# A change to a kernel

A Trainium2 kernel in raw Bass. Each change is traced through the code before it is run; then its result is given, and at the end why.

## The inputs

From the reference program:

~~~python
kernel_name = 'mk_seq_preln_d2_jaxref_r8_4b84d8'
~~~

The reference program's inputs, by name, type and shape:

~~~text
L0_attn_in_features: float32 [16, 256, 128]
L0_attn_Wq: float32 [128, 128]
L0_attn_Wk: float32 [128, 128]
L0_attn_Wv: float32 [128, 128]
L0_attn_Wo: float32 [128, 128]
L0_ffn_router_w: float32 [128, 8]
L0_ffn_router_b: float32 [8]
L0_ffn_w1: float32 [8, 128, 512]
L0_ffn_b1: float32 [8, 512]
L0_ffn_w2: float32 [8, 512, 128]
L0_ffn_b2: float32 [8, 128]
L1_attn_wq: float32 [64, 128]
L1_attn_wk: float32 [64, 128]
L1_attn_wv: float32 [64, 128]
L1_attn_wo: float32 [128, 64]
L1_ffn_w_gate: float32 [128, 8]
L1_ffn_b_gate: float32 [8]
L1_ffn_W1: float32 [8, 128, 512]
L1_ffn_b1: float32 [8, 512]
L1_ffn_W2: float32 [8, 512, 128]
L1_ffn_b2: float32 [8, 128]
~~~

## The kernel

This version passes the check below. Parts that the changes do not touch are left out, as marked.

~~~python
import concourse.bass as bass
from concourse import mybir
from concourse.alu_op_type import AluOpType as ALU
from contextlib import ExitStack
F32 = mybir.dt.float32
BF16 = mybir.dt.bfloat16
I32 = mybir.dt.int32
ACT = mybir.ActivationFunctionType
AX = mybir.AxisListType
P = 128
NSEQ, S, D = 16, 256, 128
TPS = S // P
NT = NSEQ * TPS
# ... lines 14 to 17 left out
E = 8
# ... lines 19 to 30 left out
def norm_scales(nc, t, n, start=0):
    with ExitStack() as ctx:
        step, var_ready, std_ready = t["norm_step"], t["norm_var_ready"], t["norm_std_ready"]
        block = ctx.enter_context(nc.Block(no_gpsimd_drain=True))
        stats, mean, rstd, tmp = t["stats"][:, start:NT, :], t["mean"][:, start:NT], t["rstd"][:, start:NT], t["ntmp"][:, :, start:NT]
        me, m2e, mo, m2o = stats[:, :, 1], stats[:, :, 2], stats[:, :, 4], stats[:, :, 5]
        @block.vector
        def _(dve):
            nc.vector.tensor_tensor(mean, me, mo, ALU.add)
            nc.vector.tensor_tensor(tmp[:, 0, :], me, mo, ALU.subtract)
            nc.vector.tensor_tensor(tmp[:, 1, :], m2e, m2o, ALU.add).then_inc(step, 1)
# ... lines 42 to 46 left out
            nc.vector.scalar_tensor_tensor(out=tmp[:, 3, :], in0=tmp[:, 1, :], scalar=1.0 / D, in1=tmp[:, 2, :],
                                           op0=ALU.mult, op1=ALU.add).then_inc(var_ready, 1)
# ... lines 49 to 57 left out
def scatter_rows(nc, t, scattered, k, i):
    nc.gpsimd.indirect_dma_start(out=t["queue0"], out_offset=bass.IndirectOffsetOnAxis(ap=t["rseats"][:, k, i:i + 1], axis=0),
                                 in_=t["rxr"][:, i, k, :], in_offset=None).then_inc(scattered, 16)
def causal_attention(nc, t, dram, scratch):
    NU = 12
    NB = 4
# ... lines 64 to 67 left out
    with ExitStack() as ctx:
        def sb(name, shape, dt):
            return ctx.enter_context(nc.sbuf_tensor(name, shape, dt))
        def sem(name):
            return ctx.enter_context(nc.semaphore(name))
        xn = sb("xn", [P, TPS, D], F32)
        xnT = [sb(f"xnT{i}", [D, S], F32) for i in range(NB)]
# ... lines 75 to 89 left out
        rxr, rseats, top, filled, cst = t["rxr"], t["rseats"], t["top"], t["filled"], t["cst"]
# ... lines 91 to 94 left out
        ident, identb = t["ident"], t["identb"]
# ... lines 96 to 111 left out
        o_done, rcp_ready, on_ready = sem("o_done"), sem("rcp_ready"), sem("on_ready")
        onT_done, onT_ready, out_done, x_added = sem("onT_done"), sem("onT_ready"), sem("out_done"), sem("x_added")
# ... lines 114 to 118 left out
        stats, ntmp = t["stats"], t["ntmp"]
# ... lines 120 to 151 left out
        def run(eng, body, prologue, tail):
            prologue()
            for b in range(NSEQ):
                body(b, b % NB, s1=b + LEAD < NSEQ, s2=b + 1 < NSEQ, s4=b > 0)
            tail(NSEQ - 1, (NSEQ - 1) % NB)
        @block.tensor
        def _(pe):
            def transpose_x(c, r, normed):
# ... lines 160 to 167 left out
                for s in range(TPS):
                    last = nc.tensor.transpose(mix_ps[:, bank_of(c), s * P:(s + 1) * P], xn[:, s, :], ident[:])
                last.then_inc(xnT_done, 1)
            def turn_rows(b, g, h, pair):
# ... lines 172 to 178 left out
                if bank == 1:
                    pe.wait_ge(resid_ready, min(b + LEAD, NSEQ))
                for k in range(2):
                    last = nc.tensor.transpose(mix_ps[:, bank, S + k * P:S + (k + 1) * P], rxr[:, i + k, 0, 0:D], ident[:])
# ... lines 183 to 194 left out
            def rank(g):
# ... lines 196 to 198 left out
                nc.tensor.matmul(out.rearrange("p j e -> p (j e)"), t["before"][:], rpick[:, 0:J + 1, :].rearrange("p j e -> p (j e)"),
                                 start=True, stop=False, skip_group_check=True)
                for j in range(J):
                    last = nc.tensor.matmul(out[:, j + 1:J + 1, :], t["onesb"][:],
                                            rpick[:, j:j + 1, :].to_broadcast([P, J - j, E]), start=False, stop=(j == J - 1),
                                            skip_group_check=True)
                last.then_inc(r_ranked, 1)
            def project_qk(c, r):
# ... lines 207 to 212 left out
                nc.tensor.matmul(mix_ps[:, bank_of(c), 0:S], t["wq0"][:], xnT[r][:], start=True, stop=True)
                nc.tensor.matmul(mix_ps[:, bank_of(c), S:2 * S], t["wk0"][:], xnT[r][:], start=True, stop=True).then_inc(qk_done, 1)
            def project_v(c, r, normed, projected):
# ... lines 216 to 223 left out
                for s in range(TPS):
                    last = nc.tensor.matmul(mix_ps[:, v_bank(c), s * P:(s + 1) * P], xnT[r][:, s * P:(s + 1) * P],
                                            t["wv0"][:], start=True, stop=True)
                last.then_inc(v_done, 1)
            def unit(c, r, k):
# ... lines 229 to 237 left out
                nc.tensor.matmul(bank[:, :, keys - P:keys], identb[:], t["mask_qk"][:, 0:n, :],
                                 start=True, stop=False, skip_group_check=True)
                for j in range(n):
                    last = nc.tensor.matmul(bank[:, j, :], qst[r][0:KS, h0 + j, s * P:(s + 1) * P],
                                            kst[r][0:KS, h0 + j, 0:keys], start=False, stop=True, skip_group_check=True)
# ... lines 243 to 269 left out
            def values(c, r, u):
# ... lines 271 to 276 left out
                for j in range(4):
                    nc.tensor.matmul(av_ps[32 * j:32 * j + 32, col:col + S], vaug[r % 2][:, 0, head_of(u, j), :], pT[u][:, j * S:(j + 1) * S],
                                     start=(u % 2 == 0), stop=False, tile_position=(0, 32 * j), skip_group_check=True)
                for j in range(4):
                    last = nc.tensor.matmul(av_ps[32 * j:32 * j + 32, col + P:col + S], vaug[r % 2][:, 1, head_of(u, j), :],
                                            pT[u][:, 4 * S + j * P:4 * S + (j + 1) * P], start=False, stop=(u % 2 == 1),
                                            tile_position=(0, 32 * j), skip_group_check=True)
                last.then_inc(av_done, 1)
            def transpose_o(c, r):
                pe.wait_ge(oT_ready, c + 1)
                if counts(c):
                    pe.wait_ge(x_added, c)
                pe.wait_ge(v_ready, t_v(c) * 2)
                for s in range(TPS):
                    for u in range(NQ // 2):
                        last = nc.tensor.transpose(mix_ps[:, s, u * P:(u + 1) * P], oT[r % 2][:, u, s * P:(s + 1) * P], ident[:])
                last.then_inc(o_done, 1)
            def t_v(c):
                return c + 2 if not isinstance(c, int) else min(c + 2, NSEQ)
            def transpose_on(c):
                pe.wait_ge(on_ready, 2 * (c + 1))
                for s in range(TPS):
                    last = nc.tensor.transpose(mix_ps[:, 0, s * P:(s + 1) * P], on[:, s, :], ident[:])
# ... lines 300 to 320 left out
            def body(b, r, s1=True, s2=True, s4=True):
                before, after, later = (r - 1) % NB, (r + 1) % NB, (r + LEAD) % NB
                projected = b + LEAD + 1 if s1 else NSEQ
# ... lines 324 to 380 left out
        def _(act):
            def copy_xT(c, r):
# ... lines 383 to 387 left out
                nc.scalar.copy(xnT[r][:], mix_ps[:, bank_of(c), 0:S]).then_inc(xnT_ready, 1)
            def first_part(c, r):
# ... lines 390 to 392 left out
                nc.scalar.copy(parts[r % 2][:, :, 0, :], mix_ps[:, bank_of(c), :].rearrange("p (w s) -> p w s", w=2)).then_inc(part1_ready, 1)
            def copy_mT(c, r):
# ... lines 395 to 397 left out
                nc.scalar.copy(mT[:], max_ps[:, 0, :].bitcast(BF16)[0:NPART * H, 0:S]).then_inc(mT_ready, 1)
# ... lines 399 to 404 left out
            def take_oT(c, r):
                act.wait_ge(av_done, NQ * (c + 1))
                nc.scalar.copy(oT[r % 2][:].rearrange("p u s -> p (u s)"), av_ps[:]).then_inc(oT_ready, 1)
            def copy_onT(c):
# ... lines 409 to 411 left out
                nc.scalar.copy(onT[:], mix_ps[:, 0, 0:S]).then_inc(onT_ready, 1)
# ... lines 413 to 417 left out
            def take_rows(g, h, pair):
# ... lines 419 to 425 left out
                nc.scalar.copy(rxrT[h][:, 2 * pair * P:(2 * pair + 2) * P], mix_ps[:, 1 - pair, S:2 * S]).then_inc(r_xrT_ready, 1)
            def second_rows(g, h):
                first, n = half(g, h)
                act.wait_ge(r_xr_ready, first + n)
                nc.scalar.copy(rxr[:, first:first + n, 1, 0:D], rxr[:, first:first + n, 0, 0:D]).then_inc(r_both_ready, 1)
            def take_v(c, r):
# ... lines 432 to 435 left out
                for i in range(2):
                    nc.scalar.copy(pairs[:, :, i, (DH + 1) * i:(DH + 1) * i + DH],
# ... lines 438 to 497 left out
        def _(dve):
            def token_stats(first, end, closes):
                for i in range(first, end):
                    last = nc.vector.bn_stats(stats[:, i, :], x[:, i, :])
                if closes:
                    last.then_inc(scaling, 1)
            def scales(n, first, end):
                ts = slice(first, end)
                me, m2e, mo, m2o = stats[:, ts, 1], stats[:, ts, 2], stats[:, ts, 4], stats[:, ts, 5]
                dve.wait_ge(scaling, 4 * n - 3)
                nc.vector.tensor_tensor(mean[:, ts], me, mo, ALU.add)
                nc.vector.tensor_tensor(ntmp[:, 0, ts], me, mo, ALU.subtract)
                nc.vector.tensor_tensor(ntmp[:, 1, ts], m2e, m2o, ALU.add).then_inc(scaling, 1)
# ... lines 511 to 515 left out
                nc.vector.scalar_tensor_tensor(out=ntmp[:, 3, ts], in0=ntmp[:, 1, ts], scalar=1.0 / D, in1=ntmp[:, 2, ts],
                                               op0=ALU.mult, op1=ALU.add).then_inc(var_ready, 1)
# ... lines 518 to 558 left out
            def normalise_o(c):
                dve.wait_ge(o_done, c + 1)
# ... lines 561 to 571 left out
            def add_x(c):
                dve.wait_ge(out_done, c + 1)
                xs = x[:, bass.ds(c * TPS, TPS), :].rearrange("p s d -> p (s d)")
                nc.vector.tensor_tensor(xs, mix_ps[:, 0, S:2 * S], xs, ALU.add).then_inc(x_added, 1)
                dve.wait_ge(x_added, c + 1)
                for s in range(TPS):
                    last = nc.vector.bn_stats(t["stats"][:, bass.ds(c * TPS + s, 1), :], x[:, bass.ds(c * TPS + s, 1), :])
                last.then_inc(stats_done, 1)
            done = [0]
            def link(ins):
                done[0] += 1
                ins.then_inc(r_step, 1)
                dve.wait_ge(r_step, done[0])
            def route_scales(g):
                first, n = ROUTED[g]
                ts = slice(first, first + n)
                me, m2e, mo, m2o = stats[:, ts, 1], stats[:, ts, 2], stats[:, ts, 4], stats[:, ts, 5]
                dve.wait_ge(stats_done, (first + n) // TPS)
                dve.wait_ge(xn_ready, (first + n) // TPS)
                nc.vector.tensor_tensor(mean[:, ts], me, mo, ALU.add)
                nc.vector.tensor_tensor(ntmp[:, 0, ts], me, mo, ALU.subtract)
                link(nc.vector.tensor_tensor(ntmp[:, 1, ts], m2e, m2o, ALU.add))
# ... lines 594 to 596 left out
                nc.vector.scalar_tensor_tensor(out=ntmp[:, 3, ts], in0=ntmp[:, 1, ts], scalar=1.0 / D, in1=ntmp[:, 2, ts],
                                               op0=ALU.mult, op1=ALU.add).then_inc(r_var_ready, 1)
# ... lines 599 to 602 left out
            def route_rows(g, lo, hi):
                first, n = ROUTED[g]
                for i in range(first + lo, first + min(hi, n)):
                    nc.vector.tensor_scalar(rxr[:, i, 0, 0:D], x[:, i, :], mean[:, i:i + 1], rstd[:, i:i + 1],
# ... lines 607 to 609 left out
            def take_logits(g, h):
                first, n = half(g, h)
                dve.wait_ge(r_lg_done, 2 * g + h + 1)
                nc.vector.tensor_tensor(rlg[:, 4 * h:4 * h + n, :], mix_ps[:, 0, 0:n * E].rearrange("p (t e) -> p t e", e=E),
                                        t["br0"][:].unsqueeze(1).to_broadcast([P, n, E]), ALU.add).then_inc(r_lg_read, 1)
# ... lines 615 to 629 left out
            def second_top(g):
                first, n = ROUTED[g]
                link(nc.vector.scalar_tensor_tensor(out=rl2[:, 0:n, :], in0=rpick[:, 0:n, :], scalar=MASKED, in1=rlg[:, 0:n, :],
                                                    op0=ALU.mult, op1=ALU.add))
# ... lines 634 to 640 left out
            def take_ranks(g):
# ... lines 642 to 644 left out
                link(nc.vector.tensor_tensor(rplace[:, 0:J, :], ranks[:, 0:J, :], filled[:].unsqueeze(1).to_broadcast([P, J, E]), ALU.add))
                nc.vector.tensor_tensor(filled[:], ranks[:, J, :], filled[:], ALU.add).then_inc(r_rank_read, 1)
# ... lines 647 to 654 left out
            def prologue():
# ... lines 656 to 678 left out
                nc.vector.tensor_copy(t["before"][:], t["tri"][:, 0:P])
                nc.vector.tensor_copy(t["onesb"][:], t["tri"][:, P:2 * P])
                nc.vector.tensor_copy(rxr[:, :, :, D:D + 1].bitcast(I32).rearrange("p t k a -> p t (k a)"), t["ids"][:])
# ... lines 682 to 687 left out
            def body(b, r, s1=True, s2=True, s4=True):
# ... lines 689 to 736 left out
                if s4:
                    add_x(b - 1)
            def tail(b, r):
                seat(len(ROUTED) - 1)
                normalise_o(b)
                add_x(b)
            run(dve, body, prologue, tail)
        @block.gpsimd
        def _(pool):
# ... lines 746 to 749 left out
            def drop_future(c, u):
                pool.wait_ge(probs_ready, c * NQ + u + 1)
                nc.gpsimd.tensor_tensor(turn[:, u:u + 1], t["eps"][:], t["eps"][:], ALU.add)
# ... lines 753 to 767 left out
            def prologue():
                nc.gpsimd.memset(ones_row[:], 1.0).then_inc(ones_ready, 1)
                nc.gpsimd.memset(ident[:], 0.0).then_inc(blank, 1)
# ... lines 771 to 773 left out
                for name in ("ident", "identb"):
# ... lines 775 to 856 left out
def tables(nc, dve, t, slots, b, link, counted):
    NTL = n_tiles(slots)
    cst, filled, tidx, pads = t["cst"], t["filled"], t["tidx"], t["pads"]
    tcmp, tl, ends, past, here, ef, first, row, left, padf = b
# ... lines 861 to 870 left out
    link(nc.vector.tensor_tensor_scan(ends[:], t["tri"][:, P:P + E], tl[:], 0.0, ALU.mult, ALU.add))
# ... lines 872 to 882 left out
    link(nc.vector.scalar_tensor_tensor(out=row[:], in0=ef[:], scalar=float(REGION), in1=row[:], op0=ALU.mult, op1=ALU.add))
# ... lines 884 to 897 left out
def route(nc, t, slots, w, dram, start, GT, NG):
# ... lines 899 to 903 left out
    with ExitStack() as ctx:
# ... lines 905 to 908 left out
        def sem(name):
            return ctx.enter_context(nc.semaphore(name))
        xr = [t["rxr"][:, start + i * GT:start + (i + 1) * GT, :, :] for i in range(NG)]
# ... lines 912 to 936 left out
        def _(dve):
            done = [0]
            def link(ins):
                done[0] += 1
                ins.then_inc(step, 1)
                dve.wait_ge(step, done[0])
# ... lines 943 to 954 left out
            def choose(g):
                ts, at = slice(g * GT, (g + 1) * GT), slice(start + g * GT, start + (g + 1) * GT)
                dve.wait_ge(lg_done, g + 1)
                ins = nc.vector.tensor_tensor(lg[:, ts, :], lg_ps[g % 2][:], t[f"br{w}"][:].unsqueeze(1).to_broadcast([P, GT, E]), ALU.add)
# ... lines 959 to 963 left out
                if slots == 2:
                    link(last)
                    link(nc.vector.scalar_tensor_tensor(out=l2[:], in0=pick[:, 0:GT, :], scalar=MASKED, in1=lg[:, ts, :],
                                                        op0=ALU.mult, op1=ALU.add))
                    last = pick_first(l2[:], top[:, 1, at], 1)
                last.then_inc(picked, 1)
            def seat(g):
                ts = slice(start + g * GT, start + (g + 1) * GT)
                dve.wait_ge(ranked, g + 1)
                link(nc.vector.tensor_tensor(place[:], rank_ps[:, 0:J, :], filled[:].unsqueeze(1).to_broadcast([P, J, E]), ALU.add))
                link(nc.vector.tensor_tensor(place[:], place[:], pick[:, 0:J, :], ALU.mult))
                nc.vector.tensor_tensor(filled[:], rank_ps[:, J, :], filled[:], ALU.add).then_inc(rank_read, 1)
# ... lines 976 to 995 left out
            if slots == 2:
                link(nc.vector.tensor_scalar(gtmp[:, 2, :], gtmp[:, 1, :], 1.0, None, ALU.add))
# ... lines 998 to 1003 left out
        def _(act):
            for g in range(NG):
                for h in range(2):
# ... lines 1007 to 1010 left out
                    nc.scalar.copy(xrT[h][:, 0:rows], xT_ps[h][:, 0:rows]).then_inc(xT_ready, 1)
                if slots == 2:
                    act.wait_ge(xr_ready, GT * (g + 1))
                    nc.scalar.copy(xr[g][:, :, 1, 0:D], xr[g][:, :, 0, 0:D]).then_inc(both_ready, 1)
# ... lines 1015 to 1021 left out
        def _(pe):
            def logits(g):
                for h in range(2):
# ... lines 1025 to 1028 left out
                    for k in range(cuts[h + 1] - cuts[h]):
                        last = nc.tensor.transpose(xT_ps[h][:, k * P:(k + 1) * P], xr[g][:, cuts[h] + k, 0, 0:D], t["ident"][:])
# ... lines 1031 to 1039 left out
            def rank(g):
# ... lines 1041 to 1044 left out
                nc.tensor.matmul(rank_ps[:].rearrange("p j e -> p (j e)"), t["before"][:], pick[:].rearrange("p j e -> p (j e)"),
                                 start=True, stop=False, skip_group_check=True)
                for j in range(J):
                    last = nc.tensor.matmul(rank_ps[:, j + 1:J + 1, :], t["onesb"][:],
                                            pick[:, j:j + 1, :].to_broadcast([P, J - j, E]), start=False, stop=(j == J - 1),
                                            skip_group_check=True)
# ... lines 1051 to 1070 left out
def experts(nc, t, slots, w, ys):
    W = (w + 1) * (D + 1)
    NI, pads, tidx, queue = n_tiles(slots) // 2, t["pads"], t["tidx"], t[f"queue{w}"]
    ident, wpack = t["ident"], t[f"wpack{w}"]
    with ExitStack() as ctx:
# ... lines 1076 to 1079 left out
        def sem(name):
            return ctx.enter_context(nc.semaphore(name))
        xt, xT, hT, yt = sb("xt", [P, 2, W], 4), sb("xT", [P, 2 * RT]), sb("hT", [P, 2, FC, RT]), t["yt"]
# ... lines 1083 to 1146 left out
        def _(dve):
# ... lines 1148 to 1161 left out
            def take_y(i, r):
# ... lines 1163 to 1166 left out
                ins = nc.vector.tensor_tensor(yt[par][:], y_ps[par][:, 0:2 * RT].rearrange("p (s d) -> p s d", d=D), wb[r][:, :, PK:PK + D],
                                              ALU.add)
                if not w:
                    ins.then_inc(y_ready, 1)
                else:
                    ins.then_inc(biased, 1)
                    dve.wait_ge(biased, i + 1)
                    for s in range(2):
                        last = nc.vector.scalar_tensor_tensor(out=yt[par][:, s, :], in0=yt[par][:, s, :], scalar=xt[r][:, s, W - 1:W],
                                                              in1=xt[r][:, s, D + 1:W - 1], op0=ALU.mult, op1=ALU.add)
# ... lines 1177 to 1189 left out
        def _(act):
            def take_xT(i, par):
# ... lines 1192 to 1194 left out
                nc.scalar.copy(xT[par][:], xT_ps[:, 0:2 * RT]).then_inc(xT_ready, 1)
# ... lines 1196 to 1214 left out
        def _(pe):
            def transpose_in(i, r):
# ... lines 1217 to 1219 left out
                for s in range(2):
                    last = nc.tensor.transpose(xT_ps[:, s * P:(s + 1) * P], xt[r][:, s, 0:D], ident[:])
# ... lines 1222 to 1230 left out
                        last = nc.tensor.matmul(h_ps[par][:, s, c * RT:(c + 1) * RT], wb[r][:, s, c * P:(c + 1) * P],
                                                xT[par][:, s * RT:(s + 1) * RT], start=True, stop=True)
                    last.then_inc(h_done, 1)
            def second(i, r):
                par = r % 2
                if counts(i - 1):
                    pe.wait_ge(y_ready, i - 1)
                for s in range(2):
                    pe.wait_ge(hT_ready, i * 2 + s + 1)
                    for c in range(FC):
                        last = nc.tensor.matmul(y_ps[par][:, s * D:(s + 1) * D], hT[par][:, s, c, :],
                                                wb[r][:, s, FF + FC + c * D:FF + FC + (c + 1) * D], start=(c == 0), stop=(c == FC - 1))
                last.then_inc(y_done, 1)
            transpose_in(0, 0)
            def body(i, r):
                first = isinstance(i, int) and i == 0
                if first:
                    hidden(i, r)
                if has(i + 1):
                    transpose_in(i + 1, (r + 1) % 4)
                if has(i) and not first:
                    hidden(i, r)
                if has(i - 1):
                    second(i - 1, (r - 1) % 4)
            run(pe, body)
def wait_results(sp, t, slots, w):
    for par in range(2):
        sp.wait_ge(t[f"y_stored{w}"][par], 16 * (n_tiles(slots) // 2))
DL = 64
SCALED = ((0, 2), (2, 4), (6, 4), (10, 3), (13, 3))
LATER = ((0, 8), (8, 8), (16, 8), (24, 4), (28, 4))
PIECES = ((0, 2), (2, 2), (4, 4), (8, 4), (12, 4), (16, 4), (20, 4), (24, 8))
def bridge(nc, t, dram, ys):
    AHEAD, WEIGHED, LAG, LAST = 6, 9, 3, 4
    W = D + E
    x, mean, rstd, stats, ntmp, ident = t["x"], t["mean"], t["rstd"], t["stats"], t["ntmp"], t["ident"]
    gates, top, filled, cst = t["gates"], t["top"], t["filled"], t["cst"]
    rxr, rseats, scattered, loaded = t["rxr"], t["rseats"], t["scattered"], t["loaded"]
    ys_v = ys.rearrange("(k t p) d -> k p t d", k=2, p=P)
    o = E + NTHR + n_tiles(2)
    region = cst[:, o:o + E]
    with ExitStack() as ctx:
        def sb(name, shape, dt=F32):
            return ctx.enter_context(nc.sbuf_tensor(f"{name}_1", shape, dt))
        def ps(name):
            return ctx.enter_context(nc.psum_tensor(f"{name}_1", [P, 512], F32))
        def sem(name):
            return ctx.enter_context(nc.semaphore(f"{name}_1"))
        back = sb("back", [P, 2, NT, D])
        AT, B, BT, centre, wrc = sb("AT", [D, D]), sb("B", [D, W]), sb("BT", [D, D]), sb("centre", [D, D]), sb("wrc", [D, E])
        xn = [sb(f"xn{i}", [P, TPS, D]) for i in range(2)]
        xnT = [sb(f"xnT{i}", [D, S]) for i in range(2)]
        g_sb, t1 = [sb(f"g{i}", [D, D]) for i in range(2)], [sb(f"t1{i}", [D, D]) for i in range(2)]
        m_sb = [sb(f"m{i}", [D, W + E]) for i in range(2)]
        shift, turn = sb("shift", [P, NT]), sb("turn", [P, 2 * len(LATER)])
        terms, lg, gexp, gsum = sb("terms", [P, NT, 2 * E]), sb("lg", [P, NT, E]), sb("gexp", [P, 8, E]), sb("gsum", [P, 8])
        cand, cmax = sb("cand", [P, 8, E]), sb("cmax", [P, 8])
        pick, place, posf = sb("pick", [P, 9, E], BF16), sb("place", [P, 8, E]), sb("posf", [P, 8])
        bufs = table_buffers(sb, 1)
        x_ps, g_ps, t1_ps, m_ps, rank_ps = (ps(n) for n in ("x_ps", "g_ps", "t1_ps", "m_ps", "rank_ps"))
        o_ps = [ps(f"o_ps{i}") for i in range(2)]
        weighed, added, combined, step = sem("weighed"), sem("added"), sem("combined"), sem("step")
        var_ready, std_ready, shift_ready = sem("var_ready"), sem("std_ready"), sem("shift_ready")
# ... lines 1294 to 1299 stand in the diff
        closes = {n + k - 1 - AHEAD: i for i, (n, k) in enumerate(SCALED) if n + k > AHEAD}
        routed = {(first + n) // TPS: g for g, (first, n) in enumerate(LATER)}
        halves = [(g, first + h, 4) for g, (first, n) in enumerate(LATER) for h in range(0, n, 4)]
        SLOTS = NSEQ + LAST
        def piece_of(j):
            return [c for c, (first, n) in enumerate(PIECES) if first <= j < first + n][0]
        def rows_at(i):
            return [h for h, (g, first, n) in enumerate(halves) if sum(LATER[g]) // TPS + 2 + (first - LATER[g][0]) // 4 == i]
        def choices(i):
            return [g for g, (first, n) in enumerate(LATER) if (first + n) // TPS + 1 == i]
        def roots(i):
            return 2 + sum(c < i for c in closes) + sum(a < i for a in routed)
        @block.sync
        def _(sp):
            wait_results(sp, t, 2, 0)
            for c, (first, n) in enumerate(PIECES):
                for k in range(2):
                    sp.dma_start(back[:, k, first:first + n, :], ys_v[k][:, first:first + n, :]).then_inc(loaded[c], 16)
            load_pack(nc, sp, t, dram, 1)
            store_tails(sp, t, counted, 0, 1)
        @block.gpsimd
        def _(pool):
            def scatter(j):
                g = [n for n, (first, k) in enumerate(LATER) if first <= j < first + k][0]
                pool.wait_ge(seated, g + 1)
                pool.wait_ge(xr_ready, j + 1)
                pool.wait_ge(gated, g + 1)
                nc.gpsimd.indirect_dma_start(out=t["queue1"], out_offset=bass.IndirectOffsetOnAxis(ap=rseats[:, 0, j:j + 1], axis=0),
                                             in_=rxr[:, j, :, :].rearrange("p k a -> p (k a)"), in_offset=None).then_inc(scattered, 16)
            for j in range(NT):
                pool.wait_ge(weighed, j + 1)
                nc.gpsimd.tensor_tensor(x[:, j, :], back[:, 0, j, :], x[:, j, :], ALU.add).then_inc(added, 1)
            for j in range(NT):
                scatter(j)
        @block.scalar
        def _(act):
            def weigh(c):
                for j in range(TPS * c, TPS * c + TPS):
                    act.wait_ge(loaded[piece_of(j)], 32)
                    nc.scalar.mul(back[:, 0, j, :], back[:, 0, j, :], gates[:, 0, j:j + 1]).then_inc(weighed, 1)
            def deviations(n, first, k):
                act.wait_ge(var_ready, n + 1)
                nc.scalar.activation(ntmp[:, 4, first:first + k], ntmp[:, 3, first:first + k], ACT.Sqrt, bias=t["eps"][:]).then_inc(std_ready, 1)
            def take_xg(i):
                act.wait_ge(g_done, i + 1)
                if i >= 2:
                    act.wait_ge(o_done, i - 1)
                nc.scalar.copy(xnT[i % 2][:], x_ps[:, 0:S])
                nc.scalar.copy(g_sb[i % 2][:], g_ps[:, 0:D]).then_inc(xg_ready, 1)
            def take_m(i):
                act.wait_ge(m_done, i + 1)
                if i >= 2:
                    act.wait_ge(o_done, i - 1)
                nc.scalar.copy(m_sb[i % 2][:, 0:W], m_ps[:, 0:W]).then_inc(m_ready, 1)
            def take_t1(i):
                act.wait_ge(t1_done, i + 1)
# ... lines 1356 to 1361 stand in the diff
                for j in range(first, first + n):
                    nc.scalar.activation(rxr[:, j, 0, 0:D], rxr[:, j, 1, 0:D], ACT.Identity, bias=shift[:, j:j + 1], scale=rstd[:, j:j + 1]).then_inc(xr_ready, 1)
            def weigh_choice(g):
                n = LATER[g][1]
                act.wait_ge(gate_in, g + 1)
                nc.scalar.activation(gexp[:, 0:n, :], gexp[:, 0:n, :], ACT.Exp).then_inc(gate_exp, 1)
            def prepare(function, column):
                nc.scalar.activation(turn[:, column:column + 1], t["eps"][:], function)
            act.wait_ge(ab_done, 1)
            nc.scalar.copy(AT[:], t1_ps[:, 0:D])
            nc.scalar.mul(B[:, 0:D], m_ps[:, 0:D], (3.0 / DL) ** 0.5)
            nc.scalar.mul(BT[:], x_ps[:, 0:D], (3.0 / DL) ** 0.5)
            for i in range(2):
                nc.scalar.copy(m_sb[i][:, W:W + E], g_ps[:, 0:E])
            nc.scalar.copy(wrc[:], g_ps[:, 0:E]).then_inc(ab_ready, 1)
            act.wait_ge(ab_done, 2)
            nc.scalar.copy(B[:, D:W], rank_ps[:, 0:E]).then_inc(ab_ready, 1)
            weigh(0)
            weigh(1)
            deviations(0, 0, 4)
            for c in range(2, WEIGHED):
                weigh(c)
                if c == AHEAD:
                    deviations(1, 4, 8)
            for i in range(SLOTS):
                if i < NSEQ:
                    take_xg(i)
                if 0 <= i - 1 < NSEQ:
                    take_m(i - 1)
                if i - 1 in closes:
                    n, k = SCALED[closes[i - 1]]
                    deviations(roots(i - 1), TPS * n, TPS * k)
                if i - 1 in routed:
                    deviations(roots(i - 1), *LATER[routed[i - 1]])
                    prepare(ACT.Exp, 2 * routed[i - 1])
                if i + WEIGHED < NSEQ:
# ... lines 1398 to 1403 stand in the diff
                    weigh_choice(g)
                    if g < len(LATER) - 1:
                        prepare(ACT.Sqrt, 2 * g + 1)
            store_tails(act, t, counted, E // 2, 1)
        @block.tensor
        def _(pe):
            def turn(i):
                pe.wait_ge(xn_ready, i + 1)
                if i:
                    pe.wait_ge(xg_ready, i)
                for s in range(TPS):
                    nc.tensor.transpose(x_ps[:, s * P:(s + 1) * P], xn[i % 2][:, s, :], ident[:])
                for s in range(TPS):
                    last = nc.tensor.matmul(g_ps[:, 0:D], xn[i % 2][:, s, :], xn[i % 2][:, s, :], start=(s == 0), stop=(s == TPS - 1))
                last.then_inc(g_done, 1)
            def first_product(i):
                pe.wait_ge(xg_ready, i + 1)
                if i:
                    pe.wait_ge(t1_ready, i)
                nc.tensor.matmul(t1_ps[:, 0:D], g_sb[i % 2][:], AT[:], start=True, stop=True).then_inc(t1_done, 1)
            def second_product(i):
                pe.wait_ge(t1_ready, i + 1)
                if i:
                    pe.wait_ge(m_ready, i)
                nc.tensor.matmul(m_ps[:, 0:W], t1[i % 2][:], B[:], start=True, stop=True).then_inc(m_done, 1)
            def outputs(i):
# ... lines 1430 to 1437 stand in the diff
                pe.wait_ge(picked, g + 1)
                if g:
                    pe.wait_ge(seated, g)
                out = rank_ps[:, 0:(J + 1) * E].rearrange("p (j e) -> p j e", e=E)
                nc.tensor.matmul(out.rearrange("p j e -> p (j e)"), t["before"][:], pick[:, 0:J + 1, :].rearrange("p j e -> p (j e)"),
                                 start=True, stop=False, skip_group_check=True)
                for j in range(J):
                    last = nc.tensor.matmul(out[:, j + 1:J + 1, :], t["onesb"][:], pick[:, j:j + 1, :].to_broadcast([P, J - j, E]),
                                            start=False, stop=(j == J - 1), skip_group_check=True)
                last.then_inc(ranked, 1)
            nc.tensor.matmul(t1_ps[:, 0:D], t["wkv1"][:, 0:D], t["wq1"][:], start=True, stop=True)
            nc.tensor.matmul(m_ps[:, 0:D], t["wkv1"][:, D:2 * D], t["wo1"][:], start=True, stop=True)
            nc.tensor.matmul(x_ps[:, 0:D], t["wo1"][:], t["wkv1"][:, D:2 * D], start=True, stop=True)
            pe.wait_ge(centre_ready, 1)
            nc.tensor.matmul(g_ps[:, 0:E], centre[:], t["wr1"][:], start=True, stop=True).then_inc(ab_done, 1)
            pe.wait_ge(ab_ready, 1)
            nc.tensor.matmul(rank_ps[:, 0:E], BT[:], wrc[:], start=True, stop=True).then_inc(ab_done, 1)
            pe.wait_ge(ab_ready, 2)
            for i in range(SLOTS):
                if i < NSEQ:
                    turn(i)
                if 0 <= i - 1 < NSEQ:
                    second_product(i - 1)
                if i < NSEQ:
                    first_product(i)
                if 0 <= i - 1 < NSEQ:
                    outputs(i - 1)
                for g in choices(i - 1):
                    rank(g)
        @block.vector
        def _(dve):
            done = [0]
            def link(ins):
                done[0] += 1
                ins.then_inc(step, 1)
                dve.wait_ge(step, done[0])
            def over_e(a):
                return a.unsqueeze(2).to_broadcast([P, a.shape[1], E])
            def combine_rows(c):
                for j in range(TPS * c, TPS * c + TPS):
                    dve.wait_ge(added, j + 1)
                    nc.vector.scalar_tensor_tensor(out=x[:, j, :], in0=back[:, 1, j, :], scalar=gates[:, 1, j:j + 1],
                                                   in1=x[:, j, :], op0=ALU.mult, op1=ALU.add).then_inc(combined, 1)
                for j in range(TPS * c, TPS * c + TPS):
                    dve.wait_ge(combined, j + 1)
                    last = nc.vector.bn_stats(stats[:, j, :], x[:, j, :])
                return last
            def scales(first, n):
                ts = slice(first, first + n)
                me, m2e, mo, m2o = stats[:, ts, 1], stats[:, ts, 2], stats[:, ts, 4], stats[:, ts, 5]
                nc.vector.tensor_tensor(mean[:, ts], me, mo, ALU.add)
                nc.vector.tensor_tensor(ntmp[:, 0, ts], me, mo, ALU.subtract)
                link(nc.vector.tensor_tensor(ntmp[:, 1, ts], m2e, m2o, ALU.add))
                nc.vector.tensor_scalar(mean[:, ts], mean[:, ts], 0.5, None, ALU.mult)
                link(nc.vector.scalar_tensor_tensor(out=ntmp[:, 2, ts], in0=ntmp[:, 0, ts], scalar=0.25, in1=ntmp[:, 0, ts],
                                                    op0=ALU.mult, op1=ALU.mult))
                nc.vector.scalar_tensor_tensor(out=ntmp[:, 3, ts], in0=ntmp[:, 1, ts], scalar=1.0 / D, in1=ntmp[:, 2, ts],
                                               op0=ALU.mult, op1=ALU.add).then_inc(var_ready, 1)
            def inverse(n, first, k):
                dve.wait_ge(std_ready, n + 1)
                link(nc.vector.reciprocal(rstd[:, first:first + k], ntmp[:, 4, first:first + k]))
            def normalise(i):
                if i >= 2:
                    dve.wait_ge(g_done, i - 1)
                for s in range(TPS):
# ... lines 1503 to 1517 stand in the diff
                nc.vector.tensor_tensor(lg[:, ts, :], lg[:, ts, :], terms[:, ts, 0:E], ALU.add)
            def choose(g):
                first, n = LATER[g]
                ts = slice(first, first + n)
                src, topk = lg[:, ts, :], top[:, 0, ts]
                nc.vector.scalar_tensor_tensor(out=shift[:, ts], in0=mean[:, ts], scalar=-1.0, in1=rstd[:, ts],
                                               op0=ALU.mult, op1=ALU.mult).then_inc(shift_ready, 1)
                link(nc.vector.tensor_tensor(src, src, over_e(rstd[:, ts]), ALU.mult))
                link(nc.vector.tensor_tensor(src, src, t["br1"][:].unsqueeze(1).to_broadcast([P, n, E]), ALU.add))
                link(nc.vector.reduce_max(topk, src, axis=AX.X))
                link(nc.vector.tensor_tensor(cand[:, 0:n, :], src, over_e(topk), ALU.is_equal))
                link(nc.vector.tensor_tensor(cand[:, 0:n, :], cand[:, 0:n, :], cst[:, 0:E].unsqueeze(1).to_broadcast([P, n, E]), ALU.mult))
                link(nc.vector.reduce_max(cmax[:, 0:n], cand[:, 0:n, :], axis=AX.X))
                if g:
                    dve.wait_ge(ranked, g)
                    if n < LATER[g - 1][1]:
                        link(nc.vector.memset(pick[:, n, :], 0.0))
                nc.vector.tensor_tensor(pick[:, 0:n, :], cand[:, 0:n, :], over_e(cmax[:, 0:n]), ALU.is_equal).then_inc(picked, 1)
                dve.wait_ge(picked, g + 1)
                if g:
                    dve.wait_ge(gated, g)
                nc.vector.tensor_tensor(gexp[:, 0:n, :], src, over_e(topk), ALU.subtract).then_inc(gate_in, 1)
            def gate(g):
                first, n = LATER[g]
                dve.wait_ge(gate_exp, g + 1)
                link(nc.vector.reduce_sum(gsum[:, 0:n], gexp[:, 0:n, :], axis=AX.X))
                nc.vector.reciprocal(rxr[:, first:first + n, 1, D], gsum[:, 0:n]).then_inc(gated, 1)
            def seat(g):
                first, n = LATER[g]
                ranks = rank_ps[:, 0:(n + 1) * E].rearrange("p (j e) -> p j e", e=E)
                dve.wait_ge(ranked, g + 1)
                link(nc.vector.tensor_tensor(place[:, 0:n, :], ranks[:, 0:n, :], filled[:].unsqueeze(1).to_broadcast([P, n, E]), ALU.add))
                nc.vector.tensor_tensor(filled[:], ranks[:, n, :], filled[:], ALU.add)
                link(nc.vector.tensor_tensor(place[:, 0:n, :], place[:, 0:n, :], pick[:, 0:n, :], ALU.mult))
                link(nc.vector.reduce_sum(posf[:, 0:n], place[:, 0:n, :], axis=AX.X))
                nc.vector.tensor_copy(rseats[:, 0, first:first + n], posf[:, 0:n]).then_inc(seated, 1)
                dve.wait_ge(seated, g + 1)
            nc.vector.tensor_scalar(centre[:], ident[:], -1.0 / D, None, ALU.add).then_inc(centre_ready, 1)
            nc.vector.memset(pick[:], 0.0)
            link(nc.vector.tensor_copy(filled[:], region))
            combine_rows(0)
            link(combine_rows(1))
            scales(0, 4)
            combine_rows(2)
            inverse(0, 0, 4)
            normalise(0)
            for c in range(3, AHEAD):
                last = combine_rows(c)
            link(last)
            scales(4, 8)
            for i in range(SLOTS):
                if i == 1:
                    inverse(1, 4, 8)
                if i + 1 < NSEQ:
                    normalise(i + 1)
                if i + AHEAD < NSEQ:
                    last = combine_rows(i + AHEAD)
                    if i in closes:
                        link(last)
                        n, k = SCALED[closes[i]]
                        scales(TPS * n, TPS * k)
                for g in choices(i - (LAG - 1)):
# ... lines 1580 to 1588 stand in the diff
                if i - 1 in closes:
                    n, k = SCALED[closes[i - 1]]
                    inverse(roots(i - 1), TPS * n, TPS * k)
                if i - 1 in routed:
                    inverse(roots(i - 1), *LATER[routed[i - 1]])
                for g in choices(i):
                    choose(g)
            tables(nc, dve, t, 1, bufs, link, counted)
def program(nc, dram):
    ys = nc.dram_tensor("expert_rows", (2 * NT * P, D), F32).ap()
    scratch = [nc.dram_tensor(f"parts_scratch{i}", (2, NPART, DH, H, S), BF16).ap() for i in range(2)]
    with ExitStack() as ctx:
        t = {"queue0": nc.dram_tensor("expert_queues0", (E * REGION, D + 1), F32).ap(), "queue1": nc.dram_tensor("expert_queues1", (E * REGION, 2 * (D + 1)), F32).ap(), "packs_loaded": ctx.enter_context(nc.semaphore("packs_loaded")), "scattered": ctx.enter_context(nc.semaphore("scattered"))}
        for name in ("norm_step", "norm_var_ready", "norm_std_ready"):
            t[name] = ctx.enter_context(nc.semaphore(name))
        t["tails_stored"] = ctx.enter_context(nc.semaphore("tails_stored"))
        t["yt"] = [ctx.enter_context(nc.sbuf_tensor(f"yt{i}", [P, 2, D], F32)) for i in range(2)]
        for w in range(2):
            t[f"y_stored{w}"] = [ctx.enter_context(nc.semaphore(f"y_stored{w}{i}")) for i in range(2)]
        t["loaded"] = [ctx.enter_context(nc.semaphore(f"loaded{i}")) for i in range(8)]
        def alloc(c, *named):
            for name, shape, dt in named:
                t[name] = c.enter_context(nc.sbuf_tensor(name, shape, dt))
        alloc(ctx, ("x", [P, NT, D], F32), ("stats", [P, NT, 6], F32), ("mean", [P, NT], F32), ("rstd", [P, NT], F32),
              ("ntmp", [P, 5, NT], F32), ("eps", [P, 1], F32), ("ident", [P, P], F32), ("identb", [P, P], BF16),
              ("wr0", [D, E], F32), ("br0", [P, E], F32), ("wr1", [D, E], F32), ("br1", [P, E], F32),
              ("cst", [P, NCST], F32), ("ids", [P, NT, 2], I32), ("tri", [P, 2 * P], F32), ("before", [P, P], BF16), ("onesb", [P, P], BF16),
              ("wq1", [DL, D], F32), ("wkv1", [DL, 2 * D], F32), ("wo1", [DL, D], F32),
              ("gates", [P, 2, NT], F32), ("pads", [P, n_tiles(2)], I32), ("tidx", [P, 2, n_tiles(2)], I32), ("tails", [P, E], I32), ("nothing", [P, 2 * (D + 1)], F32),
              ("rxr", [P, NT, 2, D + 1], F32), ("rseats", [P, 2, NT], mybir.dt.uint32), ("top", [P, 2, NT], F32), ("filled", [P, E], F32))
        with ExitStack() as c1:
            alloc(c1, ("wq0", [D, D], F32), ("wk0", [D, D], F32), ("wv0", [D, D], F32), ("wo0", [D, D], F32),
                  ("mask_qk", [P, 4, P], BF16))
            t["qst"] = [c1.enter_context(nc.sbuf_tensor(f"qst{i}", [P, H, S], BF16)) for i in range(4)]
            t["kst"] = [c1.enter_context(nc.sbuf_tensor(f"kst{i}", [P, H, S], BF16)) for i in range(4)]
            t["vaug"] = [c1.enter_context(nc.sbuf_tensor(f"vaug{i}", [P, TPS, H, 32], F32)) for i in range(2)]
            causal_attention(nc, t, dram, scratch)
        alloc(ctx, ("wpack0", [P, E, PK + D], F32), ("wpack1", [P, E, PK + D], F32))
        norm_scales(nc, t, 0, LATE)
        route(nc, t, 2, 0, dram, LATE, 5, 2)
        experts(nc, t, 2, 0, ys)
        bridge(nc, t, dram, ys)
        experts(nc, t, 1, 1, dram["out"])
def kernel(**inputs):
    import numpy as _np
    import concourse.bacc as _bacc
    from concourse.bass_utils import run_bass_kernel_spmd as _run
    def lay(a):
        return _np.ascontiguousarray(a)
    def by_feature(w):
        return lay(w.reshape(H, DH, D).transpose(2, 1, 0).reshape(D, D))
    def pack(w1, b1, w2):
        w1, b1, w2 = (_np.asarray(a) for a in (w1, b1, w2))
        parts = [w1, b1.reshape(E, FC, P).transpose(0, 2, 1), w2.reshape(E, FC, P, D).transpose(0, 2, 1, 3).reshape(E, P, FF)]
        return lay(_np.concatenate(parts, axis=2).transpose(1, 0, 2))
    nc = _bacc.Bacc("TRN2", target_bir_lowering=False, num_devices=1)
    i = {k: _np.asarray(v) for k, v in inputs.items()}
    x = i["L0_attn_in_features"]
    ntl = n_tiles(2)
    shape_constants = _np.concatenate([_np.broadcast_to(v, (P, len(v))) for v in (
        E - _np.arange(E), RT * _np.arange(NTHR), _np.arange(ntl), REGION * _np.arange(E), _np.arange(E))]
# ... lines 1650 to 1670 left out
~~~

## The check

Each version is built for the chip and then run in the instruction-level simulator with its race detector on. The run must end, and the outputs must be finite and agree with the reference within bounds. A version can fail by a data race, a semaphore race, a deadlock, NaN or inf, wrong values, a read of memory that it has not written, or a refusal by the build. The simulator fills memory that was never written with NaN and refuses most reads of bytes that still belong to an earlier tile.

## Change 1, to the kernel above

~~~diff
--- before.py
+++ after.py
@@ -1294,6 +1294,7 @@
         centre_ready, ab_done, ab_ready = sem("centre_ready"), sem("ab_done"), sem("ab_ready")
         xn_ready, g_done, xg_ready, t1_done, t1_ready = sem("xn_ready"), sem("g_done"), sem("xg_ready"), sem("t1_done"), sem("t1_ready")
         m_done, m_ready, o_done, x_added = sem("m_done"), sem("m_ready"), sem("o_done"), sem("x_added")
+        o_taken = sem("o_taken")
         xr_ready, picked, ranked, seated = sem("xr_ready"), sem("picked"), sem("ranked"), sem("seated")
         counted, gate_in, gate_exp, gated = sem("counted"), sem("gate_in"), sem("gate_exp"), sem("gated")
         block = ctx.enter_context(nc.Block(no_gpsimd_drain=True))
@@ -1356,6 +1357,10 @@
                 if i >= 2:
                     act.wait_ge(m_done, i - 1)
                 nc.scalar.copy(t1[i % 2][:], t1_ps[:, 0:D]).then_inc(t1_ready, 1)
+            def take_x(i):
+                out = o_ps[i % 2][:, 0:TPS * (W + E)].rearrange("p (s d) -> p s d", s=TPS)
+                act.wait_ge(o_done, i + 1)
+                nc.scalar.copy(rxr[:, i * TPS:(i + 1) * TPS, 1, 0:D], out[:, :, 0:D]).then_inc(o_taken, 1)
             def route_rows(h):
                 g, first, n = halves[h]
                 act.wait_ge(shift_ready, g + 1)
@@ -1398,6 +1403,8 @@
                     weigh(i + WEIGHED)
                 if i < NSEQ:
                     take_t1(i)
+                if 0 <= i - 1 < NSEQ:
+                    take_x(i - 1)
                 for h in rows_at(i):
                     route_rows(h)
                 for g in choices(i - 1):
@@ -1430,8 +1437,12 @@
                 pe.wait_ge(m_ready, i + 1)
                 if i >= 2:
                     pe.wait_ge(x_added, i - 1)
+                    pe.wait_ge(o_taken, i - 1)
                 for s in range(TPS):
-                    last = nc.tensor.matmul(o_ps[i % 2][:, s * (W + E):(s + 1) * (W + E)], xnT[i % 2][:, s * P:(s + 1) * P], m_sb[i % 2][:], start=True, stop=True)
+                    nc.tensor.matmul(o_ps[i % 2][:, s * (W + E):(s + 1) * (W + E)], xnT[i % 2][:, s * P:(s + 1) * P], m_sb[i % 2][:],
+                                     start=True, stop=False, skip_group_check=True)
+                    last = nc.tensor.matmul(o_ps[i % 2][:, s * (W + E):s * (W + E) + D], ident[:], x[:, i * TPS + s, :],
+                                            start=False, stop=True, skip_group_check=True)
                 last.then_inc(o_done, 1)
             def rank(g):
                 J = LATER[g][1]
@@ -1503,15 +1514,13 @@
                     j = i * TPS + s
                     last = nc.vector.tensor_scalar(xn[i % 2][:, s, :], x[:, j, :], mean[:, j:j + 1], rstd[:, j:j + 1], ALU.subtract, ALU.mult)
                 last.then_inc(xn_ready, 1)
-            def add_x(i):
+            def take_o(i):
                 out = o_ps[i % 2][:, 0:TPS * (W + E)].rearrange("p (s d) -> p s d", s=TPS)
                 dve.wait_ge(o_done, i + 1)
-                nc.vector.tensor_tensor(rxr[:, i * TPS:(i + 1) * TPS, 1, 0:D], out[:, :, 0:D], x[:, i * TPS:(i + 1) * TPS, :], ALU.add)
+                for s in range(TPS):
+                    nc.vector.bn_stats(stats[:, i * TPS + s, :], out[:, s, 0:D])
                 nc.vector.tensor_copy(terms[:, i * TPS:(i + 1) * TPS, :], out[:, :, D:W + E]).then_inc(x_added, 1)
                 dve.wait_ge(x_added, i + 1)
-                for j in range(i * TPS, (i + 1) * TPS):
-                    last = nc.vector.bn_stats(stats[:, j, :], rxr[:, j, 1, 0:D])
-                return last
             def join_terms(first, n):
                 ts = slice(first, first + n)
                 link(nc.vector.tensor_tensor(lg[:, ts, :], terms[:, ts, E:2 * E], over_e(ntmp[:, 4, ts]), ALU.mult))
@@ -1580,9 +1589,8 @@
                     seat(g)
                     gate(g)
                 if 0 <= i - 1 < NSEQ:
-                    last = add_x(i - 1)
+                    take_o(i - 1)
                     if i in routed:
-                        link(last)
                         dve.wait_ge(xn_ready, i)
                         join_terms(*LATER[routed[i]])
                         scales(*LATER[routed[i]])
~~~

### Trace

1. The diff, hunk by hunk.
 - New semaphore `o_taken` in `bridge`.
 - New ACT function `take_x(i)`: waits `o_done`, copies `o_ps[i % 2]` columns 0:D of both halves into `rxr[:, 2i:2i+2, 1, 0:D]`, increments `o_taken`.
 - ACT loop: `take_x(i - 1)` after `take_t1(i)` and before `route_rows`.
 - PE `outputs(i)`: extra wait `o_taken >= i-1`. Each half becomes a `start=True` matmul over W+E columns plus an `ident` × `x` matmul over D columns.
 - DVE `add_x` becomes `take_o`: `bn_stats` straight from PSUM, then the `terms` copy with `x_added`. The add into `rxr` goes.
 - DVE loop: calls `take_o`; `link(last)` is gone.

2. Accumulation in `o_ps`. W = D+E = 136, so W+E = 144 columns a half, 288 fp32 in all, inside the 512 of one bank. For s=0 the first matmul writes columns 0..143 with `start=True`; the second adds onto 0..127 with `start=False`. For s=1 the start clears the bits of the whole bank. Does that spoil half 0? The Trainium skill, on PSUM, says that `first_mm` clears bits and not data, and half 0 receives no further matmul. Half 1 then writes 144..287 and adds on 144..271. No two groups are open together. Columns 128..143 of each half never see `stop=True`; the skill says that `last_mm` has no observable effect. This closes.

3. Operands of the new matmul. `lhsT=ident[:]` is [128,128] F32 and `rhs=x[:, j, :]` is [128,128] F32, so the product is `ident.T @ x = x`, in the row layout that the old add used. The sum becomes out + x in fp32, the same value up to rounding. The logits come from `terms`, columns D:W+E, which the identity matmul does not touch.

4. Is `x[:, 2i+s, :]` final when PE reads it? `combine_rows(i)` writes it with `.then_inc(combined, 1)` and DVE waits `combined` before `bn_stats`. `normalise(i)` on DVE follows and increments `xn_ready`. PE `turn(i)` waits `xn_ready >= i+1`, long before `outputs(i)`. Nothing in the block writes that row later. Ordered.

5. Reuse of `o_ps`. `outputs(2)` rewrites bank 0: it waits `x_added >= 1` (`take_o(0)`) and `o_taken >= 1` (`take_x(0)`). `outputs(15)` waits for 14 of each, which is `take_o(13)` and `take_x(13)`, the last users of bank 1. Both readers are covered. In `take_o` the increment sits on the `terms` copy, after both `bn_stats` on the same in-order engine.

6. ACT now writes `rxr[...,1,0:D]` and reads it in `route_rows` with no wait on `o_taken`. Is this a same-engine read-after-write without a wait? The ordering needs a chain through another engine. In slot i, `take_x(i-1)` waits `o_done >= i`; `outputs(i-1)` had waited `o_taken >= i-2`, so `take_x(0..i-3)` are complete.
 - h0 (rows 0..3, groups 0,1) at slot 6: complete through 3.
 - h1 (rows 4..7, groups 2,3) at slot 7: complete through 4.
 - Middle, rows 16..19 at slot 14: needs 9, has 11. Rows 20..23 at slot 15: needs 11, has 12.
 - Rows 24..27 at slot 16: needs 13, has exactly 13.
 - Rows 28..31 at slot 18: needs 14 and 15, while this chain gives only 13.

7. Following the last case. `take_x(15)` is issued in ACT slot 16. `routed` has key 16, so in slot 17 ACT runs `deviations(roots(16), 28, 4)`, incrementing `std_ready` after `take_x(15)` on ACT's FIFO. An earlier ACT instruction being covered by a later one's increment is what `take_xg` uses for `xnT`; the skill calls ACT strict FIFO. DVE slot 17 runs `inverse(roots(16), ...)`, which waits that `std_ready`, and only then `choose(4)`, which increments `shift_ready` to 5. ACT slot 18 waits `shift_ready >= 5`. `gate(3)` with `gate_exp >= 4` gives a second such path. The suspicion closes with `dve.wait_ge(std_ready, n + 1)`.

8. Other users of `rxr`. `scatter(j)` waits `xr_ready >= j+1`, from ACT instructions after `take_x`. DVE `gate` writes only column D. Earlier scatters of the first layer read `rxr`; ACT reaches `take_x` only after `weigh`, which waits `loaded`, behind `wait_results` on the first expert rows. The unprinted waits inside `experts` are not decided here, but the dependence is the one that the old DVE write had.

9. `stats`. The old `link(last)` ordered the `bn_stats` before `scales`. Now `dve.wait_ge(x_added, i + 1)` follows a later copy on the same queue, so both `bn_stats` are done. `join_terms` reads `terms` after the same wait. The overwrite of mean still follows `dve.wait_ge(xn_ready, i)`. The other uses of `last` are assigned just before their `link`. `bn_stats` reads fp32 PSUM, one tensor input, which is legal on DVE.

10. Deadlock. ACT slot i waits `outputs(i-1)` in PE slot i. That needs `take_m(i-1)` (ACT slot i, earlier), `take_x(i-3)` (ACT slot i-2) and `take_o(i-3)` (DVE slot i-2). DVE slot i-2 needs `weigh(i+4)` from ACT slot i-5 and `gate_exp` from ACT slot i-3. PE `rank(3)` in slot 16 comes after `outputs(15)`; `rank(4)` in slot 18 needs `seat(3)` in DVE slot 17, which needs `rank(3)`. No cycle. In the first trips i = 0, 1 the new wait is skipped.

11. Two readers of one bank. `take_x(i)` on ACT and `take_o(i)` on DVE both start at `o_done >= i+1` and read the same `o_ps[i % 2]`, the same partitions, with nothing between them. The Trainium skill's PSUM page says that on silicon ACT-read with DVE-read on one bank × quadrant raises a collision. The check is a simulator with a race detector; two reads change no bytes, so as a conflict over data there is none. Whether the detector counts read against read as a bank conflict is not decided by any printed line. PE's writes at that time go to the other bank.

12. Weighing. Values, counts, accumulation and slot order all close. The riskiest new access is `route_rows` on rows 28..31, closed by the `std_ready` wait before `choose(4)`. What stays open is the unordered ACT and DVE reads of one bank, a real hazard on the chip and the only route to a failure (B). A pass is the likelier forecast.

Verdict before the run: it passes the check (chance of passing: 73 in 100).

### Result

The version failed with a data race.

~~~text
PsumBankConflict: PSUM bank conflict (core 0): Activation READ(o_ps0_1) and the earlier DVE READ(o_ps0_1) both use PSUM bank 5, partitions 0-31, and nothing orders them: the earlier instruction is DVE instruction #853 and engine Activation is only synchronized with DVE instructions through #839.
Prior Instruction I-8678 : DVE TensorCopy out=[dt.float32@terms_1_set:[[512, 128], [1, 32]]] in=[dt.float32@o_ps0_1_set+128:[[512, 128], [144, 2], [1, 16]]]  update:S[x_added_1]++1
Current Instruction I-7896 : ACT TensorCopy wait:S[o_done_1]>=1 out=[dt.float32@rxr_set+129:[[8256, 128], [258, 2], [1, 128]]] in=[dt.float32@o_ps0_1_set:[[512, 128], [144, 2], [1, 128]]]  update:S[o_taken_1]++1
~~~

## Trying a fix

Step 11 found this fault: I-7896 is `take_x(0)`, ACT reading `o_ps0_1` in bank 5 after only `o_done_1` >= 1; I-8678, DVE #853, is the `terms` copy of `take_o(0)`. ACT's knowledge ends at #839. `take_x(i)` must wait for `x_added`, for both banks.

~~~diff
--- before.py
+++ after.py
@@ -1360,5 +1360,5 @@
             def take_x(i):
                 out = o_ps[i % 2][:, 0:TPS * (W + E)].rearrange("p (s d) -> p s d", s=TPS)
-                act.wait_ge(o_done, i + 1)
+                act.wait_ge(x_added, i + 1)
                 nc.scalar.copy(rxr[:, i * TPS:(i + 1) * TPS, 1, 0:D], out[:, :, 0:D]).then_inc(o_taken, 1)
             def route_rows(h):
~~~

`x_added` >= i+1 follows all DVE reads of that bank, and through them `o_done`; `outputs(i+2)` still waits `o_taken`. The new risk is a cycle: ACT slot i now waits for `take_o(i-1)` in DVE slot i, which needs only ACT work of earlier slots or `take_xg` and `take_m`, issued before `take_x`. No cycle appears. A fault hidden behind the first, such as the unguarded `rxr` reads in `route_rows`, remains the main doubt. Chance of passing: 87 in 100.

The patched version passed the check.

The run bears out the cause: with one wait changed, the check passes. It was not run on a chip. The patch cures the fault: it puts `take_x(i)` after the reads of `take_o(i)`, and the bank rule forbids those two to overlap anyway. "Unguarded" in the forecast means without a direct wait: steps 6 and 7 give those `rxr` reads a path through other engines. In `outputs`, the wait on `x_added` is now implied by the one on `o_taken`.

## Why change 1 failed

The deciding rule is the Trainium skill's, on PSUM: two engines on one bank × quadrant collide, ScalarE read with VectorE read included, even at disjoint columns. By that page a chip raises `PSUM_COLLISION` when such reads overlap in time, and colliding reads mostly get wrong data. Before the change only DVE's `add_x` read `o_ps`, so no such pair existed.

The trace in hindsight. Step 11 found the exact pair and then talked it down: "two reads change no bytes, so as a conflict over data there is none." It left open whether the detector counts read against read, although the rule it had just cited does. `act.wait_ge(o_done, i + 1)` beside `dve.wait_ge(o_done, i + 1)` showed the missing order before the run. Step 12 then ranked a hazard it called real on the chip below a pass.

Step 5 checked PE's rewrite against each reader but never the two readers against each other.

Step 7, which closed the reading of `rxr` rows 28..31 through `std_ready`, holds. The patched version keeps that path, adds no direct wait on `o_taken` in `route_rows`, and passed the check.

To carry over. When a change lets a second engine access a PSUM bank × quadrant, order the two engines' accesses, through a semaphore or a chain of waits that already exists. Unordered ACT and DVE reads of one bank × quadrant conflict even though neither writes, and even when their columns are disjoint.
